# A change to a kernel

A Trainium2 kernel in raw Bass. Each change is traced through the code before it is run; then its result is given, and at the end why.

## The inputs

The reference program's inputs, by name, type and shape:

~~~text
x: float32 [6250, 256]
src: int32 [206250]
dst: int32 [206250]
edge_attr_3: float32 [206250, 3]
L0_gnn_W: float32 [256, 256]
L0_gnn_a_src: float32 [8, 32]
L0_gnn_a_dst: float32 [8, 32]
L0_gnn_edge_W: float32 [256, 3]
L0_gnn_edge_b: float32 [256]
L0_gnn_bias: float32 [256]
L0_mix_W_qkv: float32 [256, 384]
L0_mix_W_out: float32 [128, 256]
L0_mix_b_out: float32 [256]
L0_ffn_Wr: float32 [256, 8]
L0_ffn_br: float32 [8]
L0_ffn_W1: float32 [8, 256, 512]
L0_ffn_b1: float32 [8, 512]
L0_ffn_W2: float32 [8, 512, 256]
L0_ffn_b2: float32 [8, 256]
L0_ffn_gamma: float32 [256]
L0_ffn_beta: float32 [256]
~~~

## The kernel

This version passes the check below. Parts that the changes do not touch are left out, as marked.

~~~python
from contextlib import ExitStack
import math
import concourse.bass as bass
from concourse import mybir
F32 = mybir.dt.float32
BF16 = mybir.dt.bfloat16
I32 = mybir.dt.int32
ALU = mybir.AluOpType
ACT = mybir.ActivationFunctionType
AX = mybir.AxisListType
N, D = 6250, 256
E = 206250
H, DH = 8, 32
T = 125
NT = N // T
ET = E // T
K = 128
KC = D // K
HB = DH + 1
HD = H * HB
HR = HD + H
SR = HD + H
J = 15
GE = J * T
G = E // GE
# ... lines 26 to 32 stand in the diff
EK = 32
NP = 3
QK = 128
# ... lines 36 to 40 left out
CH = 2 * T
NCH = N // CH
LOADS = 10
# ... lines 44 to 49 stand in the diff
              L0_ffn_br, L0_ffn_W1, L0_ffn_b1, L0_ffn_W2, L0_ffn_b2, L0_ffn_gamma, L0_ffn_beta, out):
    assert N % T == 0 and E % GE == 0 and NT % 2 == 0 and NCH % 2 == 1 and G % 2 == 0 and W <= 2 * T
    node_table = nc.dram_tensor("node_table", (N, HR), F32, kind="Internal").ap()
    state_table = nc.dram_tensor("state_table", (N + 2 * T, SR), F32, kind="Internal").ap()
    window_table = nc.dram_tensor("window_table", (N + 2 * T, NP * HD), BF16, kind="Internal").ap()
    with ExitStack() as ctx:
        ctx.enter_context(nc.allow_non_contiguous_dma(reason="weights of a few hundred elements"))
        def sb(name, shape, dt=F32):
            return ctx.enter_context(nc.sbuf_tensor(name, shape, dt))
        def sem(name):
            return ctx.enter_context(nc.semaphore(name))
        X = sb("X", [T, NT, D])
        xnT = sb("xnT", [K, KC, N])
        lent = xnT[:, :, :].rearrange("p k n -> p (k n)")
# ... lines 64 to 66 left out
        def later(rows, shape, pattern, **sizes):
            nonlocal taken
            size = int(math.prod(shape))
            taken += size
            assert taken <= NT * 2 * QK
            return shared[0:rows, taken - size:taken].rearrange(pattern, **sizes)
        early = sb("early", [K, 4168])
        early_taken = 0
        def place(rows, shape, dt=F32, pattern=None, **sizes):
            nonlocal early_taken
            words = -(-int(math.prod(shape)) * (2 if dt == BF16 else 4) // 4)
            early_taken += words
            assert early_taken <= 4168
            view = early[0:rows, early_taken - words:early_taken]
            view = view if dt == F32 else view.bitcast(dt)
            return view.rearrange(pattern, **sizes) if pattern else view
        ident = sb("ident", [K, K])
# ... lines 84 to 135 left out
        same, apart, before = (later(T, [T], "p f -> p f") for _ in range(3))
# ... lines 137 to 147 left out
        to_i = sb("to_i", [T, 1], I32)
        taken = 0
# ... lines 150 to 156 stand in the diff
        nat_ok = sb("nat_ok", [G, 1])
        nat_loc = sb("nat_loc", [G, 1])
        nat_str = sb("nat_str", [G, 1])
        base_i = sb("base_i", [1, G], I32)
        straddle = sb("straddle", [1, G + 1])
        ok = sb("ok", [1, 2])
        ok_i = sb("ok_i", [1, 1], I32)
        last_hot = sb("last_hot", [W, G])
        iota_p = sb("iota_p", [W, 1])
        C = G * J
# ... lines 167 to 174 stand in the diff
        M = later(T, [2, J, W], "p (b j w) -> p b j w", b=2, j=J)
        MT_mem = sb("MT_mem", [W, 2 * J * T + 10], BF16)
        zpad = MT_mem[0:T, 0:NP * HD]
        init_row = MT_mem[0:T, NP * HD:NP * HD + 2 * SR].bitcast(F32)
        MT = MT_mem[:, 0:2 * J * T].rearrange("p (b j e) -> p b j e", b=2, j=J)
        nat_f = MT_mem[0:G, 0:2 * (GE + 2)].bitcast(F32)
        iota_w = sb("iota_w", [T, W])
        e0 = sb("e0", [1, W])
        src_g = sb("src_g", [T, 2, J], I32)
# ... lines 184 to 210 stand in the diff
        crow = sb("crow", [1, HD])
        taken = 0
        W1 = later(K, [TOP, KC, FF], "p (n k f) -> p n k f", n=TOP, k=KC)
        W2 = later(K, [TOP, FC, D], "p (n c f) -> p n c f", n=TOP, c=FC)
        hid = later(K, [2, TOP * FC, CH], "p (b j e) -> p b j e", b=2, j=TOP * FC)
        agg = later(T, [2, D], "p (b f) -> p b f", b=2)
        b2 = later(1, [TOP, D], "p (b f) -> p b f", b=TOP)
# ... lines 218 to 239 left out
        bank = [ctx.enter_context(nc.psum_tensor(f"bank{i}", [K, 512], F32)) for i in range(8)]
# ... lines 241 to 245 left out
        s_const = sem("s_const")
# ... lines 247 to 255 left out
        s_xnT = sem("s_xnT")
        s_xnTs = sem("s_xnTs")
        s_xnTr = sem("s_xnTr")
        s_rows = sem("s_rows")
# ... lines 260 to 267 left out
        s_ctx = sem("s_ctx")
# ... lines 269 to 271 left out
        s_mix = sem("s_mix")
        s_mixed = sem("s_mixed")
        s_passed = sem("s_passed")
# ... lines 275 to 287 left out
        g_done = sem("g_done")
        f_nat = [sem(f"f_nat{i}") for i in range(4)]
        f_natd = sem("f_natd")
# ... lines 291 to 293 left out
        f_ok = sem("f_ok")
        f_pad = sem("f_pad")
        f_wst = [sem(f"f_wst{i}") for i in range(2)]
        s_wp = sem("s_wp")
        s_wv = sem("s_wv")
# ... lines 299 to 305 stand in the diff
        f_ET = sem("f_ET")
        f_eaT = sem("f_eaT")
# ... lines 308 to 311 left out
        f_hd = sem("f_hd")
        f_relu = sem("f_relu")
# ... lines 314 to 326 stand in the diff
        f_C5 = sem("f_C5")
        f_craw = sem("f_craw")
# ... lines 329 to 332 left out
        s_x1 = sem("s_x1")
        s_yr = sem("s_yr")
        s_yT = sem("s_yT")
# ... lines 336 to 343 left out
        s_l2 = sem("s_l2")
        s_yrow, s_z = sem("s_yrow"), sem("s_z")
        s_zst, s_zmv, s_zvar, s_zsd, s_zr = (sem(n) for n in ("s_zst", "s_zmv", "s_zvar", "s_zsd", "s_zr"))
        s_n1, s_n2, s_n3, s_res = (sem(n) for n in ("s_n1", "s_n2", "s_n3", "s_res"))
# ... lines 348 to 364 stand in the diff
        COLUMNS_ACT = [n for n in range(len(column_batches)) if n not in COLUMNS_VEC]
        COLV, COLA = len(COLUMNS_VEC), len(COLUMNS_ACT)
        column_read = [(f_colv, COLUMNS_VEC.index(n) + 1) if n in COLUMNS_VEC else (f_cola, COLUMNS_ACT.index(n) + 1)
# ... lines 368 to 374 stand in the diff
            weight_loads = [
                (Wg[:, :, :], L0_gnn_W.rearrange("(k p) i -> p k i", p=K)),
# ... lines 377 to 379 left out
                (Wenc0[3:4, :], L0_gnn_edge_b.unsqueeze(0)),
# ... lines 381 to 478 left out
        def _(po):
# ... lines 480 to 492 left out
            po.memset(zrow[:, :], 0.0).then_inc(s_const, 1)
            po.iota(spare[:, :], pattern=[[0, 1]], base=N, channel_multiplier=1,
                    allow_small_or_imprecise_dtypes=True).then_inc(s_const, 1)
            po.iota(iota_p[:, :], pattern=[[0, 1]], base=0, channel_multiplier=1,
                    allow_small_or_imprecise_dtypes=True).then_inc(s_const, 1)
            po.iota(iota_w[:, :], pattern=[[1, W]], base=0, channel_multiplier=0,
                    allow_small_or_imprecise_dtypes=True).then_inc(s_const, 1)
            po.memset(identb[:, :], 0.0).then_inc(s_const, 1)
            po.memset(WencP[:, :], 0.0).then_inc(s_const, 1)
            po.memset(ew_parts[:, :, :, :], 0.0).then_inc(s_const, 1)
# ... lines 503 to 514 stand in the diff
            po.affine_select(out=ident[:, :], in_=ident[:, :], compare_op=ALU.not_equal, fill=1.0,
                             base=0, pattern=[[-1, K]], channel_multiplier=1).then_inc(s_const, 1)
            po.affine_select(out=identb[:, :], in_=identb[:, :], compare_op=ALU.not_equal, fill=1.0,
                             base=0, pattern=[[-1, K]], channel_multiplier=1).then_inc(s_const, 1)
            po.memset(e0[:, 0:1], 1.0).then_inc(s_const, 1)
            po.memset(es[:, 0:J, 18:21], 1.0).then_inc(s_const, 1)
            po.affine_select(out=lower[:, :], in_=lower[:, :], compare_op=ALU.is_gt, fill=0.0,
                             base=0, pattern=[[-1, T]], channel_multiplier=1).then_inc(s_const, 1)
            po.affine_select(out=tri8[:, :, :], in_=tri8[:, :, :], compare_op=ALU.is_gt, fill=0.0,
                             base=0, pattern=[[1, X8], [-1, X8]], channel_multiplier=0).then_inc(s_const, 1)
# ... lines 525 to 581 left out
            def in_groups():
                def gathers(g, par, piece):
                    po.wait_ge(f_agg, VN * g + piece + 1)
                    po.sem_inc(s_passed, 1)
                    for j in range(VT * piece, VT * piece + VT):
                        po.indirect_dma_start(out=Gr[:, par, j, :], out_offset=None, in_=node_table,
                                              in_offset=bass.IndirectOffsetOnAxis(ap=src_g[:, par, j:j + 1], axis=0)
                                              ).then_inc(f_G[par], 16)
                def attributes(g):
# ... lines 591 to 596 left out
                    po.sem_inc(s_passed, 1)
                    po.tensor_tensor(es_res[:, :, :], ea_g, es[:, 0:J, 0:3], ALU.subtract).then_inc(f_esp, 1)
                    po.wait_ge(f_esp, 5 * g + 2)
                    po.sem_inc(s_passed, 1)
                    po.tensor_copy(es[:, 0:J, 6:9], es_res[:, :, :]).then_inc(f_esp, 1)
                    po.wait_ge(f_esp, 5 * g + 3)
                    po.sem_inc(s_passed, 1)
                    po.tensor_tensor(es_res[:, :, :], es_res[:, :, :], es[:, 0:J, 6:9], ALU.subtract).then_inc(f_esp, 1)
                    po.wait_ge(f_esp, 5 * g + 4)
                    po.sem_inc(s_passed, 1)
# ... lines 607 to 630 stand in the diff
                    group(2 * i + 1, 1)
                group(G - 2, 0)
                group(G - 1, 1, last=True)
            po.wait_ge(f_colv, COLV)
            po.wait_ge(f_cola, COLA)
            po.wait_ge(f_ok, 4)
            grouped = po.value_load(ok_i[0:1, 0:1], min_val=0, max_val=1)
            with po.If(grouped == 1):
                in_groups()
            with po.Else():
# ... lines 641 to 647 stand in the diff
            for ki in range(KC):
                for kh in range(KC):
                    mm = pe.transpose(bank[ki][:, kh * K:(kh + 1) * K], Wg[:, kh, ki * K:(ki + 1) * K], ident[:, :])
                mm.then_inc(s_setup_pe, 1)
            for ki in range(KC):
                for kh in range(KC):
                    mm = pe.matmul(bank[2 + ki][:, 0:2 * H], Wg[:, kh, ki * K:(ki + 1) * K], a_blocks[:, kh, :],
                                   start=(kh == 0), stop=(kh == KC - 1))
                mm.then_inc(s_setup_pe, 1)
            for ki in range(KC):
                mm = pe.transpose(bank[4][:, ki * K:(ki + 1) * K], Wqkv[:, ki, 0:QK], ident[:, :])
            mm.then_inc(s_setup_pe, 1)
            pe.wait_ge(s_ewp, 15)
            for k in range(KC):
                mm = pe.transpose(bank[5][:, k * K // 2:(k + 1) * K // 2].bitcast(BF16),
# ... lines 663 to 665 left out
            def turn(t, par):
                pe.wait_ge(s_xn, t + 1)
                pe.wait_ge(s_xnTs, t + 1)
                for k in range(KC):
                    mm = pe.transpose(bank[par][:, k * T:(k + 1) * T], xn[:, par, k * K:(k + 1) * K], ident[0:T, 0:T])
                mm.then_inc(s_xnT, 1)
            def node_rows(t, par):
# ... lines 673 to 678 left out
                for k in range(KC):
                    mm = pe.matmul(bank[4 + par][0:T, 0:2 * QK], xnTs[:, par, k, :], Wqkv[:, k, QK:3 * QK],
# ... lines 681 to 740 left out
            for n, (kind, dest, sources, scale) in enumerate(column_batches):
# ... lines 742 to 744 left out
                for k, source in enumerate(sources):
                    mm = pe.transpose(bank[n % 4][0:T, k * G:(k + 1) * G], source, idg)
# ... lines 747 to 749 left out
            def any_order():
                with pe.Fori(0, ET) as t:
# ... lines 752 to 759 left out
                    for b in range(2):
                        mm = pe.matmul(bank[3 + b][0:T, 0:4 * T], ones[0:T, 0:T],
                                       spread[:, 4 * b:4 * b + 4, :].rearrange("p h e -> p (h e)"), start=True, stop=True)
                    mm.then_inc(g_p, 1)
# ... lines 764 to 766 left out
            def in_groups():
                enc, spread_h, mt, sums, small, turned = bank[0:2], bank[2:4], bank[4], bank[5], bank[6], bank[7]
                def turn_attributes(g, n):
                    pe.wait_ge(f_es, 4 * g + 4)
                    pe.wait_ge(f_eaT, g + 1)
                    pe.wait_ge(f_craw, g + 1)
# ... lines 773 to 779 stand in the diff
                    pe.wait_ge(f_MT, BN * gx + b + 1)
                    for k in range(BT):
                        mm = pe.transpose(mt[:, k * T:(k + 1) * T], M[:, px, BT * b + k, :], ident[0:T, 0:T])
                    mm.then_inc(f_MTp, 1)
                def tile(gx, px, kx, j):
                    if j == 0:
                        pe.wait_ge(f_eaT, gx + 2)
                        pe.wait_ge(f_win[px], 16 * kx + 16)
# ... lines 788 to 791 left out
                    pe.matmul(enc[n][0:T, 0:HD], eaTg[EK * q:EK * (q + 1), px, j // EQ, :],
                              WencP[EK * q:EK * (q + 1), :], start=True, stop=True).then_inc(f_enc, 1)
                    pe.wait_ge(f_prod, J * gx + j + 1)
                    for part in range(NP):
                        mm = pe.matmul(spread_h[n][0:T, 0:HD], MT[:, px, j, :], win[:, px, part, :],
                                       start=(part == 0), stop=(part == NP - 1))
# ... lines 798 to 824 stand in the diff
                        pe.wait_ge(f_P, gy + 1)
                    for j in range(VT * piece, VT * piece + VT):
                        mm = pe.matmul(sums[:, 0:HD], M[:, py, j, :], Gr[:, py, j, 0:HD], start=(j == 0), stop=False)
                    if piece == VN - 1:
# ... lines 829 to 864 stand in the diff
                    step(2 * i + 1, 1, i, 2 * i, 0, i)
                    step(2 * i + 2, 0, i + 1, 2 * i + 1, 1, i)
                step(G - 1, 1, G // 2 - 1, G - 2, 0, G // 2 - 1, last=True)
                step(None, None, None, G - 1, 1, G // 2 - 1)
            pe.wait_ge(f_ok, 4)
# ... lines 870 to 874 left out
            with pe.Fori(0, NT // 2) as i:
                for par in range(2):
# ... lines 877 to 879 left out
                    for k in range(KC):
                        mm = pe.transpose(bank[par][:, k * T:(k + 1) * T], xn[:, par, k * K:(k + 1) * K], ident[0:T, 0:T])
                    mm.then_inc(s_yT, 1)
            pe.wait_ge(s_ysum, 1)
            for k in range(KC):
                mm = pe.matmul(bank[2][0:1, 0:X8], ysum[:, k:k + 1], Wr[:, k, :], start=(k == 0), stop=(k == KC - 1))
# ... lines 886 to 891 left out
            def hidden(c, cp):
                for j in range(TOP * FC):
                    n, f = j // FC, j % FC
                    pe.wait_ge(s_hid, TOP * FC * c + j + 1)
                    for k in range(KC):
                        mm = pe.matmul(bank[j % 4][:, 0:CH], W1[:, n, k, f * K:(f + 1) * K],
# ... lines 898 to 917 left out
        def _(ac):
# ... lines 919 to 947 left out
            with ac.Fori(0, NT // 10) as i:
                ac.wait_ge(s_kshift, i + 1)
                for j in range(10):
                    t = 10 * i + j
                    ac.wait_ge(s_ctx, t + 1)
                    ac.activation(kexp[:, j % 2, :], KV[:, bass.ds(t, 1), 0:QK].rearrange("p a f -> p (a f)"),
                                  ACT.Exp).then_inc(s_kexp, 1)
            def any_order():
                with ac.Fori(0, ET) as t:
                    ac.wait_ge(g_v, v_done("shift", t))
                    ac.activation(ew[:, :], shifted[:, :], ACT.Exp).then_inc(g_ew, 1)
            def in_groups():
                enc, mt, sums, turned = bank[0:2], bank[4], bank[5], bank[7]
                def attributes(g):
                    ac.wait_ge(f_ET, g + 1)
                    par = attributes.par
# ... lines 964 to 970 stand in the diff
                                  mt[:, 0:BT * T].rearrange("p (k e) -> p k e", k=BT), ACT.Copy).then_inc(f_MT, 1)
                def encode(gx, px, j):
                    n = (px + j) % 2
                    ac.wait_ge(f_enc, J * gx + j + 1)
                    ac.wait_ge(f_prod, J * gx + j + 1)
                    ac.activation(er[:, n, :], enc[n][0:T, 0:HD], ACT.Relu).then_inc(f_relu, 1)
                def step(gx, px, kx, gy, py, ky, last=False):
                    if gx is not None:
                        onehot(gx, px, 0)
                        onehot(gx, px, 1)
                    for j in range(J):
                        if gx is not None:
# ... lines 983 to 993 stand in the diff
                        if gx is not None and j == 10 and not last:
# ... lines 995 to 1001 stand in the diff
                attributes(0)
                step(0, 0, 0, None, None, None)
# ... lines 1004 to 1006 left out
                step(G - 1, 1, G // 2 - 1, G - 2, 0, G // 2 - 1, last=True)
# ... lines 1008 to 1047 left out
                    roots(2 * i + cp)
            roots(NCH - 1)
# ... lines 1050 to 1056 stand in the diff
                ve.sem_inc(s_passed, 1)
                for j in range(PER_LOAD):
                    ve.bn_stats(stats[:, j, :], X[:, bass.ds(PER_LOAD * part + j, 1), :]
                                .rearrange("p a f -> p (a f)")).then_inc(s_stats, 1)
                ve.wait_ge(s_stats, PER_LOAD * (n + 1))
                ve.sem_inc(s_passed, 1)
# ... lines 1063 to 1238 left out
            def in_groups():
                spread_h, small, turned = bank[2:4], bank[6], bank[7]
# ... lines 1241 to 1246 left out
                def product(gx, px, j):
# ... lines 1248 to 1250 left out
                    ve.wait_ge(f_red, J * gx + j + 1)
                    ve.tensor_tensor(pr[:, n, :], er[:, n, :], spread_h[n][0:T, 0:HD], ALU.mult).then_inc(f_prod, 1)
                def add_up(gx, px, j):
                    n = (px + j) % 2
                    ve.wait_ge(f_prod, J * gx + j + 3)
                    ve.tensor_reduce(al[:, px, j, :], pr[:, n, :].rearrange("p (h b) -> p h b", h=H), AX.X,
                                     ALU.add).then_inc(f_red, 1)
                def scores(gy, py, ky):
                    ve.wait_ge(f_red, J * gy + J + 2)
# ... lines 1260 to 1312 stand in the diff
                    ve.tensor_tensor(rows[:, :, :, 0:DH], rows[:, :, :, 0:DH],
                                     rows[:, :, :, DH:HB].broadcast_to([T, VT, H, DH]), ALU.mult).then_inc(f_v, 1)
                def carried(gy):
                    ve.wait_ge(f_fac, gy + 1)
# ... lines 1317 to 1359 stand in the diff
                    step(2 * i + 2, 0, i + 1, 2 * i + 1, 1, i)
                step(G - 1, 1, G // 2 - 1, G - 2, 0, G // 2 - 1, last=True)
                step(None, None, None, G - 1, 1, G // 2 - 1)
            steps = 0
            def did(ins, s=f_natd):
                nonlocal steps
                ins.then_inc(s, 1)
                steps += 1
                ve.wait_ge(s, steps)
# ... lines 1369 to 1374 left out
            did(ve.tensor_copy(nat_f[:, 1:GE + 1], nat_dst[:, :].bitcast(I32)))
            did(ve.tensor_copy(nat_nextf[:, :], nat_next[:, :]))
            did(ve.tensor_tensor(nat_dst[:, 0:GE - 1], nat_f[:, 2:GE + 1], nat_f[:, 1:GE], ALU.subtract))
            did(ve.tensor_reduce(nat_gap[:, 0:1], nat_dst[:, 0:GE - 1], AX.X, ALU.min))
            did(ve.tensor_tensor(nat_gap[:, 1:2], nat_nextf[:, :], nat_f[:, GE:GE + 1], ALU.subtract))
            did(ve.tensor_tensor(nat_str[:, :], nat_nextf[:, :], nat_f[:, GE:GE + 1], ALU.is_equal))
            did(ve.tensor_tensor(nat_loc[:, :], nat_f[:, GE:GE + 1], nat_f[:, 1:2], ALU.subtract))
# ... lines 1382 to 1389 stand in the diff
            ve.wait_ge(f_rows, 1)
            ve.tensor_reduce(ok[:, 0:1], bank[6][0:1, 0:G], AX.X, ALU.min).then_inc(f_natd, 1)
            ve.wait_ge(f_natd, NAT_STEPS + 1)
# ... lines 1393 to 1398 stand in the diff
                ve.wait_ge(f_turn, n + 1)
                kind, dest, _, scale = column_batches[n]
                ve.tensor_scalar(dest, bank[n % 4][0:T, 0:G * dest.shape[1]].rearrange("p (j g) -> p j g", g=G),
                                 scale, None, ALU.mult).then_inc(f_colv, 1)
            ve.wait_ge(f_cola, COLA)
            ve.wait_ge(f_colv, COLV)
            ve.wait_ge(f_ok, 4)
# ... lines 1406 to 1467 left out
                done(ve.tensor_scalar(r["first"][:, :], r["rank"][:, :], float(n), None, ALU.is_equal))
# ... lines 1469 to 1541 left out
~~~

## The check

Each version is built for the chip and then run in the instruction-level simulator with its race detector on. The run must end, and the outputs must be finite and agree with the reference within bounds. A version can fail by a data race, a semaphore race, a deadlock, NaN or inf, wrong values, a read of memory that it has not written, or a refusal by the build. The simulator fills memory that was never written with NaN and refuses most reads of bytes that still belong to an earlier tile.

## Change 1, to the kernel above

~~~diff
--- before.py
+++ after.py
@@ -26,7 +26,7 @@
 W = 128
 BT = 3
 BN = J // BT
-VT = 5
+VT = 3
 VN = J // VT
 EQ = 4
 EB = (J + EQ - 1) // EQ
@@ -44,6 +44,8 @@
 PER_LOAD = NT // LOADS
 EPS = 1e-5
 LOW = -3.0e38
+BREAK = -1.0e38
+JR = J + 1
 CAPACITY = float(math.ceil(N * 1.25 / X8))
 def gps_block(nc, x, src, dst, edge_attr_3, L0_gnn_W, L0_gnn_a_src, L0_gnn_a_dst, L0_gnn_edge_W,
               L0_gnn_edge_b, L0_gnn_bias, L0_mix_W_qkv, L0_mix_W_out, L0_mix_b_out, L0_ffn_Wr,
@@ -150,7 +152,7 @@
         nat_src = later(G, [GE], "p f -> p f")
         nat_dst = later(G, [GE], "p f -> p f")
         nat_ea = later(G, [3 * GE], "p f -> p f")
-        nat_new = later(G, [GE + 1], "p f -> p f")
+        nat_new = later(G, [GE], "p f -> p f")
         nat_next = sb("nat_next", [G, 1], I32)
         nat_nextf = sb("nat_nextf", [G, 1])
         nat_gap = sb("nat_gap", [G, 4])
@@ -167,8 +169,14 @@
         col_src = lent[0:T, 0:C].bitcast(I32)
         col_loc = lent[0:T, C:2 * C]
         col_new = lent[0:T, 2 * C:3 * C]
-        col_last = lent[0:T, 3 * C:4 * C]
+        rows_at = 3 * C
+        any_new = lent[0:1, rows_at:rows_at + H * JR + 1]
+        end_row = lent[0:1, rows_at + 256:rows_at + 256 + H * JR]
+        head_row = lent[0:1, rows_at + 512:rows_at + 512 + H * JR]
+        into_f = lent[0:1, rows_at + 768:rows_at + 768 + H * JR]
+        into_b = lent[0:1, rows_at + 1024:rows_at + 1024 + H * JR + 1]
         col_ea = lent[0:T, 4 * C:7 * C]
+        assert 1024 + H * JR < C and H * JR == K
         taken = 0
         early_taken = 0
         Gr = later(T, [2, J, HR], "p (b j f) -> p b j f", b=2, j=J)
@@ -184,27 +192,25 @@
         win = place(W, [2, NP, HD], BF16, "p (b n f) -> p b n f", b=2, n=NP)
         es = sb("es", [T, EB * EQ, EK], BF16)
         es_res = sb("es_res", [T, J, 3])
-        penB = sb("penB", [T, J, H])
+        penB = sb("penB", [T, H, JR])
         eaTg = place(K, [2, EB, T], BF16, "p (b q e) -> p b q e", b=2, q=EB)
-        penT = place(J * H, [2, T], F32, "p (b e) -> p b e", b=2)
+        penT = place(K, [2, T + 1], F32, "p (b e) -> p b e", b=2)
         er = place(T, [2, HD], F32, "p (b f) -> p b f", b=2)
         pr = place(T, [2, HD], F32, "p (b f) -> p b f", b=2)
         al = place(T, [2, J, H], F32, "p (b j h) -> p b j h", b=2, j=J)
         alx = place(T, [J, H], F32, "p (j h) -> p j h", j=J)
-        alL = place(T, [J, H], F32, "p (j h) -> p j h", j=J)
-        Fs = place(J * H, [T])
-        Fm = sb("Fm", [T, 2, J, H + 1])
-        cmr = sb("cmr", [1, H + 1])
-        pres = sb("pres", [W, J + 1])
-        wmx = place(W, [J + 1, H], F32, "p (j h) -> p j h", h=H)
-        mW = sb("mW", [W, H])
-        mWr = sb("mWr", [W, H])
-        mWp = sb("mWp", [W, H, NP], BF16)
-        mE = place(T, [J * H])
+        alL = place(T, [H, JR], F32, "p (h k) -> p h k", h=H)
+        by_tile = alL.rearrange("p h k -> p k h")[:, 0:J, :]
+        run_f = place(K, [T])
+        run_b = place(K, [T])
+        ends = sb("ends", [K, 2])
+        into = sb("into", [K, 2])
+        c_old = sb("c_old", [1, H])
+        part_from = sb("part_from", [1, G + 1])
         dsh = place(T, [J * H])
         hot = sb("hot", [W, 2])
         Ps = place(W, [2, HD], F32, "p (b f) -> p b f", b=2)
-        c_raw = sb("c_raw", [1, SR])
+        c_raw = sb("c_raw", [1, HD])
         c_dif = sb("c_dif", [1, H])
         c_fac = sb("c_fac", [1, H])
         c_fs = sb("c_fs", [1, H])
@@ -299,7 +305,6 @@
         f_es = sem("f_es")
         f_esp = sem("f_esp")
         f_src = sem("f_src")
-        f_last = sem("f_last")
         f_hot = sem("f_hot")
         f_G = [sem(f"f_G{i}") for i in range(2)]
         f_win = [sem(f"f_win{i}") for i in range(2)]
@@ -314,13 +319,17 @@
         f_prod = sem("f_prod")
         f_red = sem("f_red")
         f_al0, f_al = sem("f_al0"), sem("f_al")
-        f_C1, f_scan, f_C2, f_Fm = sem("f_C1"), sem("f_scan"), sem("f_C2"), sem("f_Fm")
-        f_cm = sem("f_cm")
+        f_C1 = sem("f_C1")
+        f_C2 = sem("f_C2")
         f_C3 = sem("f_C3")
+        f_C4 = sem("f_C4")
         f_w = sem("f_w")
-        f_C4 = sem("f_C4")
-        f_mE, f_dsh, f_exp = sem("f_mE"), sem("f_dsh"), sem("f_exp")
-        f_dif, f_fac, f_fs, f_crow = sem("f_dif"), sem("f_fac"), sem("f_fs"), sem("f_crow")
+        MAX_STEPS = ("old least lead fwd bwd head breaks endrow headrow across_f across_b first dif clamp "
+                     "into again_f again_b both shift").split()
+        def w_done(name, g):
+            return len(MAX_STEPS) * g + len(MAX_STEPS) + MAX_STEPS.index(name) + 1
+        f_exp = sem("f_exp")
+        f_fac, f_fs, f_crow = sem("f_fac"), sem("f_fs"), sem("f_crow")
         f_v = sem("f_v")
         f_agg = sem("f_agg")
         f_P = sem("f_P")
@@ -348,17 +357,18 @@
         s_out = [sem(f"s_out{i}") for i in range(2)]
         f_eaTb = sem("f_eaTb")
         NAT_STEPS = 15
+        MESSAGES_AT, SUM_AT = (6, 8, 10, 12, 13), (8, 10, 12, 13, 14)
+        START = 9
         column_batches = []
         def batches(kind, dest, sources, scale=1.0):
             for a in range(0, len(sources), 4):
                 part = sources[a:a + 4]
                 column_batches.append((kind, dest[:, a:a + len(part), :], part, scale))
-        def tiles_of(nat, at=0):
-            return [nat[:, j * T + at:(j + 1) * T + at] for j in range(J)]
+        def tiles_of(nat):
+            return [nat[:, j * T:(j + 1) * T] for j in range(J)]
         batches("src", col_src.rearrange("p (g j) -> p j g", j=J), tiles_of(nat_src))
         batches("loc", col_loc.rearrange("p (g j) -> p j g", j=J), tiles_of(nat_dst))
-        batches("new", col_new.rearrange("p (g j) -> p j g", j=J), tiles_of(nat_new), LOW)
-        batches("last", col_last.rearrange("p (g j) -> p j g", j=J), tiles_of(nat_new, 1))
+        batches("new", col_new.rearrange("p (g j) -> p j g", j=J), tiles_of(nat_new), BREAK)
         batches("ea", col_ea.rearrange("p (g m) -> p m g", m=3 * J),
                 [nat_ea[:, 3 * T * j + c:3 * T * (j + 1):3] for j in range(J) for c in range(3)])
         COLUMNS_VEC = [n for n, b in enumerate(column_batches) if b[0] == "src" or n % 2]
@@ -368,7 +378,7 @@
                        for n in range(len(column_batches))]
         block = ctx.enter_context(nc.Block())
         WEIGHT_LOADS = 15
-        CONSTS = 35
+        CONSTS = 34
         @block.sync
         def _(sp):
             x_tiles = x.rearrange("(t p) f -> p t f", p=T)
@@ -503,12 +513,11 @@
             po.memset(zpad[:, :], 0.0).then_inc(s_const, 1)
             po.memset(e0[:, :], 0.0).then_inc(s_const, 1)
             po.memset(es[:, :, :], 0.0).then_inc(s_const, 1)
-            po.memset(c_raw[:, :], 0.0).then_inc(s_const, 1)
             po.memset(straddle[:, :], 0.0).then_inc(s_const, 1)
             po.memset(nat_next[:, :], N).then_inc(s_const, 1)
             po.iota(r["num"][:, :], pattern=[[1, X8]], base=0, channel_multiplier=0,
                     allow_small_or_imprecise_dtypes=True).then_inc(s_const, 1)
-            n = 21
+            n = 20
             po.wait_ge(s_init, 1)
             po.memset(init_row[:, HD:SR], LOW).then_inc(s_init, 1)
             po.wait_ge(s_const, n)
@@ -607,24 +616,27 @@
                     po.tensor_copy(es[:, 0:J, 12:15], es_res[:, :, :]).then_inc(f_esp, 1)
                     for at, of in ((3, 0), (9, 0), (15, 6)):
                         po.tensor_copy(es[:, 0:J, at:at + 3], es[:, 0:J, of:of + 3]).then_inc(f_es, 1)
-                    po.tensor_copy(penB[:, :, :], col_new[:, bass.ds(J * g, J)].unsqueeze(2)
-                                   .broadcast_to([T, J, H])).then_inc(f_es, 1)
+                    po.tensor_copy(penB[:, :, 0:J], col_new[:, bass.ds(J * g, J)].unsqueeze(1)
+                                   .broadcast_to([T, H, J])).then_inc(f_es, 1)
                 zero = 0
                 def group(g, par, last=False):
                     po.wait_ge(f_agg, VN * g + 1)
                     po.sem_inc(s_passed, 1)
                     po.tensor_copy(src_g[:, par, :], col_src[:, bass.ds(J * g, J)]).then_inc(f_src, 1)
-                    po.tensor_copy(Fm[:, par, :, H:H + 1], col_last[:, bass.ds(J * g, J)].unsqueeze(2)
-                                   ).then_inc(f_last, 1)
                     po.wait_ge(f_src, g + 1)
                     gathers(g, par, 0)
                     if not last:
                         attributes(g + 1)
-                    gathers(g, par, 1)
-                    gathers(g, par, 2)
+                    for piece in range(1, VN):
+                        gathers(g, par, piece)
                     po.wait_ge(f_craw, g + 2)
                     po.sem_inc(s_passed, 1)
                     po.tensor_copy(hot[:, par:par + 1], last_hot[:, bass.ds(g, 1)]).then_inc(f_hot, 1)
+                for buffer, value in ((hot[:, 1:2], 0.0), (Ps[:, 1, :], 0.0), (into_f, 0.0),
+                                      (into_b, 0.0), (any_new, BREAK), (penB[:, :, :], BREAK), (alL[:, :, :], 0.0),
+                                      (penT[:, 0, T:T + 1], 0.0), (penT[:, 1, T:T + 1], 0.0)):
+                    po.memset(buffer, value).then_inc(f_hot, 1)
+                po.wait_ge(f_hot, START)
                 attributes(zero)
                 with po.Fori(0, G // 2 - 1) as i:
                     group(2 * i, 0)
@@ -641,7 +653,7 @@
                 any_order()
         @block.tensor
         def _(pe):
-            for s, credit in ((s_xnT, 2), (s_rows, 2), (s_ctx, 2), (s_mix, 2), (s_yT, 2), (s_l2, 4), (f_hd, 2 * J), (f_agg, 6)):
+            for s, credit in ((s_xnT, 2), (s_rows, 2), (s_ctx, 2), (s_mix, 2), (s_yT, 2), (s_l2, 4), (f_hd, 2 * J), (f_agg, 2 * VN)):
                 pe.sem_inc(s, credit)
             pe.wait_ge(s_const, CONSTS)
             pe.wait_ge(s_wload, WEIGHT_LOADS * 16)
@@ -773,7 +785,7 @@
                     for b in range(EB):
                         pe.transpose(turned[:, 64 * b:64 * b + 64].bitcast(BF16)[:, 0:T],
                                      es[:, EQ * b:EQ * b + EQ, :].rearrange("p j r -> p (j r)"), identb[0:T, 0:T])
-                    pe.transpose(turned[0:J * H, 256:256 + T], penB[:, :, :].rearrange("p j h -> p (j h)"),
+                    pe.transpose(turned[:, 256:256 + T], penB[:, :, :].rearrange("p h k -> p (h k)"),
                                  ident[0:T, 0:T]).then_inc(f_ET, 1)
                 def turn_onehot(gx, px, b):
                     pe.wait_ge(f_M, BN * gx + b + 1)
@@ -798,27 +810,23 @@
                     mm.then_inc(f_hd, 1)
                 def scores_to_rows(gy):
                     pe.wait_ge(f_al, gy + 1)
-                    pe.wait_ge(f_mE, gy + 1)
-                    pe.transpose(small[0:J * H, 0:T], alL[:, :, :].rearrange("p j h -> p (j h)"),
-                                 ident[0:T, 0:T]).then_inc(f_C1, 1)
-                def maxima_to_columns(gy):
-                    pe.wait_ge(f_scan, gy + 1)
-                    pe.transpose(small[0:T, 0:J * H], Fs[:, :], ident[0:J * H, 0:J * H]).then_inc(f_C2, 1)
-                def maxima_by_window_row(gy, py):
-                    pe.wait_ge(f_Fm, gy + 1)
-                    pe.wait_ge(f_last, gy + 1)
-                    pe.wait_ge(f_cm, 2 * gy + 2)
-                    for j in range(J):
-                        pe.matmul(small[:, (H + 1) * j:(H + 1) * (j + 1)], M[:, py, j, :], Fm[:, py, j, :],
-                                  start=True, stop=True)
-                    pe.matmul(small[:, (H + 1) * J:(H + 1) * (J + 1)], e0[:, :], cmr[:, :],
-                              start=True, stop=True).then_inc(f_C3, 1)
-                def maxima_to_edges(gy, py):
-                    pe.wait_ge(f_w, 8 * gy + 8)
-                    for j in range(J):
-                        mm = pe.matmul(small[0:T, H * NP * j:H * NP * (j + 1)], MT[:, py, j, :],
-                                       mWp[:, :, :].rearrange("p h n -> p (h n)"), start=True, stop=True)
-                    mm.then_inc(f_C4, 1)
+                    pe.wait_ge(f_w, w_done("shift", gy) - len(MAX_STEPS))
+                    pe.transpose(small[:, 0:T], alL[:, :, :].rearrange("p h k -> p (h k)"), ident[0:T, 0:T])
+                    pe.wait_ge(f_w, w_done("least", gy))
+                    pe.transpose(small[0:1, 384:384 + K], ends[:, 1:2], ident[:, :]).then_inc(f_C1, 1)
+                def ends_to_row(gy):
+                    pe.wait_ge(f_w, w_done("head", gy))
+                    pe.transpose(small[0:1, 128:128 + K], run_f[:, T - 1:T], ident[:, :])
+                    pe.transpose(small[0:1, 256:256 + K], ends[:, 0:1], ident[:, :]).then_inc(f_C2, 1)
+                def into_to_columns(gy):
+                    pe.wait_ge(f_w, w_done("across_b", gy))
+                    pe.sem_inc(s_passed, 1)
+                    for n, row in enumerate((into_f, into_b[:, 1:K + 1])):
+                        mm = pe.transpose(small[:, 126 + n:127 + n], row, ident[0:1, 0:1])
+                    mm.then_inc(f_C3, 1)
+                def maxima_to_edges(gy):
+                    pe.wait_ge(f_w, w_done("both", gy))
+                    pe.transpose(small[0:T, 0:K], run_f[:, :], ident[:, :]).then_inc(f_C4, 1)
                 def add_messages(gy, py, piece):
                     pe.wait_ge(f_v, VN * gy + piece + 1)
                     if piece == 0:
@@ -829,36 +837,35 @@
                         pe.wait_ge(f_crow, gy + 1)
                         mm = pe.matmul(sums[:, 0:HD], e0[:, :], crow[:, :], start=False, stop=True)
                     mm.then_inc(f_agg, 1)
-                def last_node(gy, py, turned_read):
-                    pe.wait_ge(f_P, gy + 2)
-                    pe.wait_ge(f_hot, gy + 1)
-                    pe.wait_ge(f_eaT, turned_read)
-                    pe.matmul(turned[0:1, 0:HD], hot[:, py:py + 1], Ps[:, py, :], start=True, stop=True)
-                    pe.matmul(turned[0:1, HD:SR], hot[:, py:py + 1], mW[:, :], start=True, stop=True).then_inc(f_C5, 1)
+                def last_node_before(gy, py):
+                    pe.wait_ge(f_P, gy + 1)
+                    pe.wait_ge(f_hot, gy + START)
+                    pe.wait_ge(f_eaT, gy + 2)
+                    pe.matmul(turned[0:1, 0:HD], hot[:, 1 - py:2 - py], Ps[:, 1 - py, :],
+                              start=True, stop=True).then_inc(f_C5, 1)
                 def step(gx, px, kx, gy, py, ky, last=False):
-                    if gx is not None:
-                        turn_onehot(gx, px, 0)
                     if gy is not None:
                         scores_to_rows(gy)
                     if gx is not None:
+                        turn_onehot(gx, px, 0)
                         turn_onehot(gx, px, 1)
                     for j in range(J):
                         if gx is not None:
                             tile(gx, px, kx, j)
+                        if gy is not None and j == 1:
+                            ends_to_row(gy)
                         if gy is not None and j == 2:
-                            maxima_to_columns(gy)
+                            into_to_columns(gy)
                         if gx is not None and j in (2, 5, 8):
                             turn_onehot(gx, px, j // 3 + 2)
                         if gy is not None and j == 4:
-                            maxima_by_window_row(gy, py)
+                            maxima_to_edges(gy)
                         if gy is not None and j == 6:
-                            maxima_to_edges(gy, py)
+                            last_node_before(gy, py)
                         if gx is not None and j == 10 and not last:
                             turn_attributes(gx + 1, gx + 2)
-                        if gy is not None and j in (10, 12, 14):
-                            add_messages(gy, py, (j - 10) // 2)
-                    if gy is not None:
-                        last_node(gy, py, G + 1 if last or gx is None else gy + 4)
+                        if gy is not None and j in SUM_AT:
+                            add_messages(gy, py, SUM_AT.index(j))
                 turn_attributes(0, 1)
                 step(0, 0, 0, None, None, None)
                 with pe.Fori(0, G // 2 - 1) as i:
@@ -964,7 +971,7 @@
                     ac.activation(eaTg[:, par, :, :],
                                   turned[:, 0:64 * EB].bitcast(BF16).rearrange("p (b e) -> p b e", b=EB)[:, :, 0:T],
                                   ACT.Copy).then_inc(f_eaTb, 1)
-                    ac.activation(penT[:, par, :], turned[0:J * H, 256:256 + T], ACT.Copy).then_inc(f_eaT, 1)
+                    ac.activation(penT[:, par, 0:T], turned[:, 256:256 + T], ACT.Copy).then_inc(f_eaT, 1)
                 def onehot(gx, px, b):
                     ac.wait_ge(f_MTp, BN * gx + b + 1)
                     ac.activation(MT[:, px, BT * b:BT * (b + 1), :],
@@ -983,11 +990,11 @@
                             encode(gx, px, j)
                         if gx is not None and j in (2, 5, 8):
                             onehot(gx, px, j // 3 + 2)
+                        if gy is not None and j == 4:
+                            ac.wait_ge(f_w, w_done("clamp", gy))
+                            ac.activation(c_fac[:, :], c_dif[:, :], ACT.Exp).then_inc(f_fac, 1)
                         if gy is not None and j == 6:
-                            ac.wait_ge(f_dif, 2 * gy + 2)
-                            ac.activation(c_fac[:, :], c_dif[:, :], ACT.Exp).then_inc(f_fac, 1)
-                        if gy is not None and j == 8:
-                            ac.wait_ge(f_dsh, gy + 1)
+                            ac.wait_ge(f_w, w_done("shift", gy))
                             ac.activation(Gr[:, py, :, 0:HD].rearrange("p j (h b) -> p j h b", h=H)[:, :, :, DH:HB],
                                           dsh[:, :].rearrange("p (j h) -> p j h", h=H).unsqueeze(3),
                                           ACT.Exp).then_inc(f_exp, 1)
@@ -995,7 +1002,7 @@
                             attributes.par = 1 - px
                             attributes(gx + 1)
                     if gy is not None:
-                        ac.wait_ge(f_agg, VN * gy + VN + 6)
+                        ac.wait_ge(f_agg, VN * gy + 3 * VN)
                         ac.wait_ge(f_stored, gy + 1)
                         ac.activation(Ps[:, py, :], sums[:, 0:HD], ACT.Copy).then_inc(f_P, 1)
                 attributes.par = 0
@@ -1050,7 +1057,7 @@
         @block.vector
         def _(ve):
             ve.memset(kmax[:, :], LOW).then_inc(s_kmax, 2)
-            for s, credit in ((s_mixed, 2), (s_x1, 2), (s_z, 4), (g_done, 1), (s_wv, 8), (f_prod, 2), (f_red, 2), (f_mE, 1), (f_craw, 3)):
+            for s, credit in ((s_mixed, 2), (s_x1, 2), (s_z, 4), (g_done, 1), (s_wv, 8), (f_prod, 2), (f_red, 2), (f_w, len(MAX_STEPS)), (f_craw, 2)):
                 ve.sem_inc(s, credit)
             def part_stats(part, n):
                 ve.wait_ge(s_mv, n)
@@ -1260,53 +1267,57 @@
                     ve.wait_ge(f_G[py], 16 * J * ky + 16 * J)
                     ve.tensor_tensor(alx[:, :, :], al[:, py, :, :], Gr[:, py, :, HD:HR], ALU.add).then_inc(f_al0, 1)
                     ve.wait_ge(f_al0, gy + 1)
-                    ve.scalar_tensor_tensor(out=alL[:, :, :], in0=alx[:, :, :], scalar=0.2, in1=alx[:, :, :],
+                    ve.scalar_tensor_tensor(out=by_tile, in0=alx[:, :, :], scalar=0.2, in1=alx[:, :, :],
                                             op0=ALU.mult, op1=ALU.max).then_inc(f_al, 1)
+                def w(ins):
+                    ins.then_inc(f_w, 1)
+                def before_scores(gy, py):
+                    heads = end_row.rearrange("p (h k) -> p h k", k=JR)
+                    w(ve.tensor_copy(c_old[:, :].unsqueeze(2), into_f.rearrange("p (h k) -> p h k", k=JR)[:, :, J:JR]))
+                    w(ve.tensor_reduce(ends[:, 1:2], penT[:, py, 0:T], AX.X, ALU.min))
+                    ve.wait_ge(f_w, w_done("old", gy))
+                    w(ve.tensor_scalar(heads[:, :, 0:1], c_old[:, :].unsqueeze(2), part_from[0:1, bass.ds(gy, 1)],
+                                       None, ALU.add))
                 def running_maxima(gy, py):
                     ve.wait_ge(f_C1, gy + 1)
-                    ve.tensor_tensor_scan(Fs[:, :], penT[:, py, :], small[0:J * H, 0:T], LOW, ALU.add,
-                                          ALU.max).then_inc(f_scan, 1)
-                def keep_last(gy, py):
+                    w(ve.tensor_tensor_scan(run_f[:, :], penT[:, py, 0:T], small[:, 0:T], BREAK, ALU.add, ALU.max))
+                    w(ve.tensor_tensor_scan(run_b[:, ::-1], penT[:, py, T:0:-1], small[:, 0:T][:, ::-1], BREAK,
+                                            ALU.add, ALU.max))
+                    ve.wait_ge(f_w, w_done("bwd", gy))
+                    w(ve.tensor_tensor(ends[:, 0:1], run_b[:, 0:1], penT[:, py, 0:1], ALU.add))
+                    w(ve.tensor_copy(any_new[:, 1:K + 1], small[0:1, 384:384 + K]))
+                def maxima_over_tiles(gy):
                     ve.wait_ge(f_C2, gy + 1)
-                    ve.wait_ge(f_last, gy + 1)
-                    ve.tensor_tensor(Fm[:, py, :, 0:H], small[0:T, 0:J * H].rearrange("p (j h) -> p j h", h=H),
-                                     Fm[:, py, :, H:H + 1].broadcast_to([T, J, H]), ALU.mult).then_inc(f_Fm, 1)
-                    went_on = straddle[0:1, bass.ds(gy, 1)]
-                    ve.wait_ge(f_craw, gy + 3)
-                    ve.tensor_scalar(cmr[:, 0:H], c_raw[:, HD:SR], went_on, None, ALU.mult).then_inc(f_cm, 1)
-                    ve.tensor_copy(cmr[:, H:H + 1], went_on).then_inc(f_cm, 1)
-                def window_maxima(gy):
-                    by_tile = small[:, 0:(H + 1) * (J + 1)].rearrange("p (j c) -> p j c", c=H + 1)
+                    w(ve.tensor_copy(end_row.rearrange("p (h k) -> p h k", k=JR)[:, :, 1:JR],
+                                     small[0:1, 128:128 + K].rearrange("p (h k) -> p h k", k=JR)[:, :, 0:J]))
+                    w(ve.tensor_copy(head_row, small[0:1, 256:256 + K]))
+                    ve.wait_ge(f_w, w_done("endrow", gy))
+                    w(ve.tensor_tensor_scan(into_f, any_new[:, 0:K], end_row, BREAK, ALU.add, ALU.max))
+                    ve.wait_ge(f_w, w_done("headrow", gy))
+                    w(ve.tensor_tensor_scan(into_b[:, 0:K][:, ::-1], any_new[:, K:0:-1], head_row[:, ::-1], BREAK,
+                                            ALU.add, ALU.max))
+                    ve.wait_ge(f_w, w_done("across_b", gy))
+                    w(ve.tensor_tensor(c_dif[:, :].unsqueeze(2), end_row.rearrange("p (h k) -> p h k", k=JR)[:, :, 0:1],
+                                       into_b[:, 0:K].rearrange("p (h k) -> p h k", k=JR)[:, :, 0:1], ALU.max))
+                    ve.wait_ge(f_w, w_done("first", gy))
+                    w(ve.tensor_tensor(c_dif[:, :], c_old[:, :], c_dif[:, :], ALU.subtract))
+                    ve.wait_ge(f_w, w_done("dif", gy))
+                    w(ve.tensor_scalar(c_dif[:, :], c_dif[:, :], 0.0, None, ALU.min))
+                def node_maxima(gy, py):
                     ve.wait_ge(f_C3, gy + 1)
-                    ve.tensor_scalar(pres[:, :].unsqueeze(2), by_tile[:, :, H:H + 1], 1.0, -LOW, ALU.subtract,
-                                     ALU.mult).then_inc(f_w, 1)
-                    ve.wait_ge(f_w, 8 * gy + 1)
-                    ve.tensor_tensor(wmx[:, :, :], by_tile[:, :, 0:H], pres[:, :].unsqueeze(2)
-                                     .broadcast_to([W, J + 1, H]), ALU.add).then_inc(f_w, 1)
-                    ve.wait_ge(f_w, 8 * gy + 2)
-                    ve.tensor_reduce(mW[:, :], wmx[:, :, :].rearrange("p j h -> p h j"), AX.X, ALU.max).then_inc(f_w, 1)
-                    ve.wait_ge(f_w, 8 * gy + 3)
-                    ve.tensor_copy(mWp[:, :, 0:1], mW[:, :].unsqueeze(2)).then_inc(f_w, 1)
-                    ve.tensor_tensor(c_dif[:, :], c_raw[:, HD:SR], mW[0:1, :], ALU.subtract).then_inc(f_dif, 1)
-                    ve.wait_ge(f_w, 8 * gy + 4)
-                    ve.tensor_tensor(mWr[:, :].unsqueeze(2), mW[:, :].unsqueeze(2), mWp[:, :, 0:1],
-                                     ALU.subtract).then_inc(f_w, 1)
-                    ve.wait_ge(f_w, 8 * gy + 5)
-                    ve.tensor_copy(mWp[:, :, 1:2], mWr[:, :].unsqueeze(2)).then_inc(f_w, 1)
-                    ve.wait_ge(f_dif, 2 * gy + 1)
-                    ve.tensor_scalar(c_dif[:, :], c_dif[:, :], 0.0, None, ALU.min).then_inc(f_dif, 1)
-                    ve.wait_ge(f_w, 8 * gy + 6)
-                    ve.tensor_tensor(mWr[:, :].unsqueeze(2), mWr[:, :].unsqueeze(2), mWp[:, :, 1:2],
-                                     ALU.subtract).then_inc(f_w, 1)
-                    ve.wait_ge(f_w, 8 * gy + 7)
-                    ve.tensor_copy(mWp[:, :, 2:3], mWr[:, :].unsqueeze(2)).then_inc(f_w, 1)
+                    w(ve.tensor_copy(into[:, :], small[:, 126:128]))
+                    ve.wait_ge(f_w, w_done("into", gy))
+                    w(ve.tensor_tensor_scan(run_f[:, :], penT[:, py, 0:T], small[:, 0:T], into[:, 0:1],
+                                            ALU.add, ALU.max))
+                    w(ve.tensor_tensor_scan(run_b[:, ::-1], penT[:, py, T:0:-1], small[:, 0:T][:, ::-1],
+                                            into[:, 1:2], ALU.add, ALU.max))
+                    ve.wait_ge(f_w, w_done("again_b", gy))
+                    w(ve.tensor_tensor(run_f[:, :], run_f[:, :], run_b[:, :], ALU.max))
                 def shift(gy):
                     ve.wait_ge(f_C4, gy + 1)
-                    ve.tensor_reduce(mE[:, :], small[0:T, 0:J * H * NP].rearrange("p (m n) -> p m n", n=NP), AX.X,
-                                     ALU.add).then_inc(f_mE, 1)
-                    ve.wait_ge(f_mE, gy + 2)
-                    ve.tensor_tensor(dsh[:, :], alL[:, :, :].rearrange("p j h -> p (j h)"), mE[:, :],
-                                     ALU.subtract).then_inc(f_dsh, 1)
+                    w(ve.tensor_tensor(dsh[:, :].rearrange("p (j h) -> p j h", h=H), by_tile,
+                                       small[0:T, 0:K].rearrange("p (h k) -> p k h", h=H)[:, 0:J, :],
+                                       ALU.subtract))
                 def messages(gy, py, piece):
                     ve.wait_ge(f_exp, gy + 1)
                     rows = Gr[:, py, VT * piece:VT * (piece + 1), 0:HD].rearrange("p j (h b) -> p j h b", h=H)
@@ -1317,43 +1328,46 @@
                     ve.tensor_scalar(c_fs[:, :], c_fac[:, :], straddle[0:1, bass.ds(gy, 1)], None,
                                      ALU.mult).then_inc(f_fs, 1)
                     ve.wait_ge(f_fs, gy + 1)
-                    ve.wait_ge(f_agg, VN * gy + 6)
+                    ve.wait_ge(f_craw, gy + 3)
+                    ve.wait_ge(f_agg, VN * gy + 2 * VN)
                     ve.tensor_tensor(crow[:, :].rearrange("p (h b) -> p h b", h=H),
                                      c_raw[:, 0:HD].rearrange("p (h b) -> p h b", h=H),
                                      c_fs[:, :].unsqueeze(2).broadcast_to([1, H, HB]), ALU.mult).then_inc(f_crow, 1)
-                def last_node(gy):
+                def last_node_before(gy):
                     ve.wait_ge(f_C5, gy + 1)
-                    ve.wait_ge(f_crow, gy + 1)
-                    ve.tensor_copy(c_raw[:, :], turned[0:1, 0:SR]).then_inc(f_craw, 1)
+                    ve.tensor_copy(c_raw[:, :], turned[0:1, 0:HD]).then_inc(f_craw, 1)
                 def step(gx, px, kx, gy, py, ky, last=False):
+                    if gy is not None:
+                        scores(gy, py, ky)
+                        before_scores(gy, py)
                     if gx is not None:
                         onehot(gx, px, 0)
                         onehot(gx, px, 1)
                     if gy is not None:
-                        scores(gy, py, ky)
+                        running_maxima(gy, py)
                     for j in range(J):
                         if gx is not None:
                             product(gx, px, j)
                             if j:
                                 add_up(gx, px, j - 1)
+                        if gy is not None and j == 1:
+                            maxima_over_tiles(gy)
                         if gx is not None and j in (0, 3, 6):
                             onehot(gx, px, j // 3 + 2)
-                        if gy is not None and j == 1:
-                            running_maxima(gy, py)
                         if gy is not None and j == 3:
-                            keep_last(gy, py)
+                            node_maxima(gy, py)
                         if gy is not None and j == 5:
-                            window_maxima(gy)
-                        if gy is not None and j == 7:
                             shift(gy)
-                        if gy is not None and j in (9, 11, 13):
-                            messages(gy, py, (j - 9) // 2)
-                        if gy is not None and j == 13:
+                        if gy is not None and j in MESSAGES_AT:
+                            messages(gy, py, MESSAGES_AT.index(j))
+                        if gy is not None and j == 9:
+                            last_node_before(gy)
+                        if gy is not None and j == 11:
                             carried(gy)
                     if gx is not None:
                         add_up(gx, px, J - 1)
-                    if gy is not None:
-                        last_node(gy)
+                ve.wait_ge(f_hot, START)
+                ve.wait_ge(f_natd, NAT_STEPS + 2)
                 step(0, 0, 0, None, None, None)
                 with ve.Fori(0, G // 2 - 1) as i:
                     step(2 * i + 1, 1, i, 2 * i, 0, i)
@@ -1382,8 +1396,8 @@
             did(ve.tensor_scalar(nat_gap[:, 2:3], nat_loc[:, :], -1.0, float(W - 1), ALU.mult, ALU.add))
             did(ve.tensor_reduce(nat_ok[:, :], nat_gap[:, 0:3], AX.X, ALU.min))
             did(ve.tensor_scalar(nat_dst[:, :], nat_f[:, 1:GE + 1], nat_f[:, 1:2], None, ALU.subtract))
-            did(ve.tensor_tensor(nat_new[:, :], nat_f[:, 1:GE + 2], nat_f[:, 0:GE + 1], ALU.not_equal))
-            did(ve.memset(nat_new[:, 0:GE + 1:T], 1.0))
+            did(ve.tensor_tensor(nat_new[:, :], nat_f[:, 1:GE + 1], nat_f[:, 0:GE], ALU.not_equal))
+            did(ve.memset(nat_new[:, 0:1], 0.0))
             ve.wait_ge(f_nat[2], 16)
             did(ve.tensor_copy(nat_src[:, :], nat_src[:, :].bitcast(I32)))
             assert steps == NAT_STEPS
@@ -1393,6 +1407,9 @@
             ve.tensor_scalar(ok_i[:, :], ok[:, 0:1], 0.0, None, ALU.is_ge).then_inc(f_ok, 1)
             ve.tensor_copy(base_i[:, :], bank[6][0:1, 128:128 + G]).then_inc(f_ok, 1)
             ve.tensor_copy(straddle[:, 1:G + 1], bank[6][0:1, 256:256 + G]).then_inc(f_ok, 1)
+            ve.wait_ge(f_ok, 3)
+            ve.tensor_scalar(part_from[:, :], straddle[:, :], 1.0, -BREAK, ALU.subtract,
+                             ALU.mult).then_inc(f_natd, 1)
             ve.tensor_scalar(last_hot[:, :], bank[6][:, 384:384 + G], iota_p[:, :], None,
                              ALU.is_equal).then_inc(f_ok, 1)
             for n in COLUMNS_VEC:
~~~

### Trace

1. Hunks in order, without judgement.
 - VT 5→3, so VN=5. BREAK=-1e38 and JR=16 are new, and H*JR=128=K.
 - nat_new loses a column.
 - col_last's space becomes any_new, end_row, head_row, into_f and into_b on partition 0 of `lent`.
 - penB, penT and alL take 16 slots per head. run_f, run_b, ends, into, c_old and part_from replace Fs, Fm, cmr, pres, wmx, mW* and mE. c_raw shrinks to HD.
 - f_w counts 19 named steps per group. f_last, f_scan, f_Fm, f_cm, f_mE, f_dsh and f_dif go.
 - The "last" column batch goes. CONSTS becomes 34 and n becomes 20.
 - Pool gets nine start memsets on f_hot. The f_agg credit becomes 10, f_craw 2, f_w 19.
 - PE, ScalarE and VectorE steps are rebuilt around bank 6 (`small`) and bank 7 (`turned`).
 - nat_new's first column becomes 0, and part_from is computed after straddle.

2. Space. G=110 and C=1650, so rows_at=4950. into_b ends at offset 1153, below C. In `early`, penT, alL, run_f and run_b take 252+128+125+125=630 words where penT, alL, Fs, wmx and mE took 250+120+125+128+120=743. It shrinks.

3. First writers. any_new, into_f, into_b, penB, alL, penT's column T, hot[:,1] and Ps[:,1] are memset by Pool, and VectorE waits `f_hot, START` with START=9, the length of the list. end_row is written by "lead" (k=0) and "endrow" (k=1..15), and head_row in full by "headrow". c_raw loses its memset. carried(0) waits f_craw 3 = credit 2 + last_node_before(0), which writes it. part_from is covered by `ve.wait_ge(f_natd, NAT_STEPS + 2)`. Nothing is read early here. Earlier users of these `early` bytes stand in left-out lines.

4. Counters. f_agg after group gy is 10+5(gy+1)=5gy+15, which ScalarE's `VN * gy + 3 * VN` asks for. gathers(g, piece) needs 5g+piece+1, that is, that piece of group g-2. Group 0 passes on credit. One memset left each of CONSTS and n. The constants agree.

5. Does the moved last-node read deadlock or read too early? PE waits `f_P, gy + 1`. The old first add_messages(0) needed the same value, so one credit stands in left-out code. hot for gy-1 gives f_hot=9+gy, the asked value. Pool's write of hot for g waits f_craw g+2, reached after last_node_before(g-1), whose hot read it must follow. `turned` was read by ScalarE for gx: tile j=0 waits f_eaT gx+2, earlier on the same PE queue. In the tail step gx is None and gy+2=G+1 covers group G-1. turn_attributes(gx+1) at j=10 waits f_craw gx+2, supplied by VectorE at j=9. No cycle appears.

6. Cross-engine progress in a middle step. VectorE at j=1 waits C2, which PE issues after tile 1. PE at j=2 waits across_b, which VectorE issues at j=1. VectorE at j=3 waits C3 from PE j=2. PE at j=4 waits "both" from VectorE j=3. ScalarE at j=6 waits "shift" from VectorE j=5, and messages at j=6 wait f_exp. Each arrow points backwards, so a hang does not follow.

7. Scan values. any_new[0]=BREAK, and each head's pad slot 15 has penB=BREAK, so heads do not mix. BREAK plus BREAK is -2e38, still finite, and the max then returns to a score or about -1e38. The reverse scan uses penT[T:0:-1], 125 entries, with column T=0 so the tile end adds no break. Group 0 has straddle[0]=0, so part_from=-1e38 and lead is -1e38. The forward and backward passes joined by "both" give each node's maximum. The values hold.

8. Same-engine hazards on VectorE. "lead" waits "old", "head" waits "bwd", across_f waits "endrow" (a later count than "breaks"), "first" waits "across_b", and "both" waits "again_b". Each scan and subtraction has at most one PSUM input. The Trainium skill (VectorE) says the DRAIN after every DVE op does not make a same-engine read after write safe, and these waits supply the semaphore. The reversed operands have step -1; the Trainium skill does not say whether the scan takes them or a pointer initial value.

9. Bank 6, each PE write against each VectorE read.
 - scores_to_rows waits the previous "shift", the last read of the former group. Good.
 - ends_to_row: `pe.wait_ge(f_w, w_done("head", gy))`, then transposes into small[0:1,128:256] and [256:384].
 - VectorE issues `w(ve.tensor_tensor(ends[:, 0:1], ...))`, which is "head", and right after it `w(ve.tensor_copy(any_new[:, 1:K + 1], small[0:1, 384:384 + K]))`, which is "breaks". For gy=0 head makes f_w 25 and breaks 26. PE is released at 25.
 So does anything else hold PE until 26? The bytes are disjoint, but both are in bank 6, partition 0.

10. Searching for another order at gy=0, gx=1.
 - Between C1 and ends_to_row PE does turn_onehot 0 and 1 (f_M from VectorE onehots issued before running_maxima) and tiles 0 and 1.
 - tile 1 waits f_prod 15+2=17. With credit 2 and group 0's 15 products, 17 is reached before group 1's first product, the first VectorE instruction after "breaks" that raises it.
 - ScalarE's encode 0 and 1 wait at most f_prod 17 as well.
 - Tile lines 788 to 791 are left out. The printed waits give no order.
 - In the tail step, gx=None, PE runs no tiles at all: it goes from C1 straight to the head wait. There only f_w 19gy+25 stands between PE's write and the read counted at 19gy+26.

11. Consequence. The PSUM page of the Trainium skill says a TensorE write and a VectorE read in one bank and quadrant at once raise PSUM_COLLISION even at disjoint columns. "breaks" starts as "head" ends, just when PE is released.

12. Remaining bank 6 writes. into_to_columns waits across_b, after both row copies, and VectorE then works only in SBUF. maxima_to_edges waits "both", after every scan. shift waits C4. These close.

13. Weighing. Space, counters, first writes, values and progress hold. The fault met first is the unordered pair in bank 6: "breaks" reading small[0:1,384:512] against ends_to_row's transposes, released one count early. It arises in every group and is plainest in the tail step. The forecast is a PSUM bank conflict reported as a race; doubt remains over the left-out tile waits for middle steps and over whether the detector works per bank.

Verdict before the run: it fails with a data race (chance of passing: 30 in 100).

### Result

The version failed with a data race.

~~~text
PsumBankConflict: PSUM bank conflict (core 0): PE WRITE(bank6) and the earlier DVE READ(bank6) both use PSUM bank 6, partitions 0-31, and nothing orders them: the earlier instruction is DVE instruction #635 and engine PE is only synchronized with DVE instructions through #634.
Prior Instruction I-3993 : DVE TensorCopy out=[dt.float32@xnT_set+4951:[[12500, 1], [1, 128]]] in=[dt.float32@bank6_set+384:[[512, 1], [1, 128]]]  update:S[f_w]++1
Current Instruction I-1590 :  PE Matmult wait:S[f_w]>=R[PE_tmp_1587] out=[dt.float32@bank6_set+128:[[512, 1], [1, 128]]] in=[dt.float32@ident_set:[[128, 128], [1, 128]], dt.float32@early_set+3212:[[4168, 128], [1, 1]]] start_tensor_calc=True stop_tensor_calc=True is_transpose=True tile_size=(128, 32) tile_position=(0, 0) 
~~~

## Trying a fix

Steps 9 to 11 found this. DVE I-3993, the TensorCopy reading `bank6_set+384`, is "breaks" and #635; PE's I-1590, writing `bank6_set+128`, is the first transpose of `ends_to_row`. Its `f_w` wait for "head" covers only #634. The wait must count "breaks".

~~~diff
--- before.py
+++ after.py
@@ -816,5 +816,5 @@
                     pe.transpose(small[0:1, 384:384 + K], ends[:, 1:2], ident[:, :]).then_inc(f_C1, 1)
                 def ends_to_row(gy):
-                    pe.wait_ge(f_w, w_done("head", gy))
+                    pe.wait_ge(f_w, w_done("breaks", gy))
                     pe.transpose(small[0:1, 128:128 + K], run_f[:, T - 1:T], ident[:, :])
                     pe.transpose(small[0:1, 256:256 + K], ends[:, 0:1], ident[:, :]).then_inc(f_C2, 1)
~~~

"breaks" follows "head" on VectorE and raises `f_w` to 19gy+26 without waiting for PE, so the later wait closes no cycle and changes no count. It still covers `run_f` and `ends`. The other printed bank 6 writes wait "least" with the former "shift", "across_b" or "both", each after the last read before it. What remains is a second fault hidden behind this one, in values or in left-out waits. Chance of passing: 77 in 100.

The patched version passed the check.

The pass confirms that waiting for "breaks" orders the pair and brings no deadlock; the patched version was not run on a chip. It cures the fault with no more order than that read needs. The only overlap that it takes from PE's first transpose of `ends_to_row` is the one with "breaks", which is the fault itself, since that transpose writes bank 6; nothing of the change is lost. The code shows no second place to mend.

## Why change 1 failed

The deciding rule is in the message and on the PSUM page of the Trainium skill: two engines on one bank and quadrant need an order, whatever the columns. Before the change each PE handshake on `small` waited for a VectorE count (`f_scan`, `f_Fm`, `f_w`, `f_mE`) that no later VectorE read of that bank followed before the PE write that the wait released. On a chip an overlap raises PSUM_COLLISION, and colliding reads mostly return wrong data, here in the break row.

The trace in hindsight. Step 9 decided it: 25 for "head", 26 for "breaks", same bank, disjoint columns. Step 10 looked for another order; its 15+2=17 recounts correctly, since group 0's 15 products plus the credit reach what tile 1 asks.

Step 12's "VectorE then works only in SBUF" is too wide: in a middle step `product` still reads `spread_h`, banks 2 and 3. It does not touch bank 6, so that step's conclusion stands.

Step 10 left the unseen tile lines 788 to 791 open. The message shows that nothing orders the reported pair; the register-held wait value makes a loop trip, and so a middle step, likely. Step 13's doubt whether the detector works per bank is settled. Step 8's doubts about reversed scan operands and a pointer initial value close for the build and simulator only, as the patched version keeps both. Step 5 inferred an `f_P` credit that stands in left-out code, and step 3 left earlier users of the `early` bytes open; the passing run reported no fault at either. No second fault showed.

To carry over. When a change has one engine issue several counted steps and another engine wait on one of them by name, check that no later step before the next handshake still touches the PSUM bank and quadrant the waiter will read or write, even at other columns, unless another wait orders the two.
